# A change to a kernel

A Trainium2 kernel in raw Bass. Each change is traced through the code before it is run; then its result is given, and at the end why.

## The inputs

From the reference program:

~~~python
kernel_name = 'mk_macaron_d1_jaxref_r8_aa1f4d'
~~~

The reference program's inputs, by name, type and shape:

~~~text
L0_attn_x: float32 [4, 512, 256]
L0_attn_W_in: float32 [256, 256]
L0_attn_W_out: float32 [256, 256]
L0_attn_log_A: float32 [32, 8]
L0_attn_W_dt: float32 [32, 256]
L0_attn_b_dt: float32 [32]
L0_ffn_gate_w: float32 [16, 256]
L0_ffn_gate_b: float32 [16]
L0_ffn_w1_shared: float32 [256, 176]
L0_ffn_w2_shared: float32 [176, 256]
L0_ffn_w3_shared: float32 [256, 176]
L0_ffn_w1_routed: float32 [16, 256, 176]
L0_ffn_w2_routed: float32 [16, 176, 256]
L0_ffn_w3_routed: float32 [16, 256, 176]
~~~

## The kernel

This version passes the check below. Parts that the changes do not touch are left out, as marked.

~~~python
import concourse.bass as bass
from concourse import mybir
from contextlib import ExitStack
import numpy as np
B, T, D = 4, 512, 256
H = 176
NE, TOPK = 16, 4
HEADS = 32
P = 128
N = B * T
NT = N // P
DC = D // P
HC = H // 2
HB = H - P
HD = P + 64
NSLOT_MAX = (N * TOPK + NE * (P - 1)) // P
UN = 4
NS = NSLOT_MAX
NT_TE = -(-NS // UN) * UN
STEPS = NT + NS
LAG_X, LAG_H, LAG_T, LAG_Y = 0, 1, 2, 4
PE_UN = 2 * UN
NHD = 4
DVE_UP = (0, 1, 2, 3, 15)
POOL_UP = tuple(e for e in range(NE) if e not in DVE_UP)
SH_ENDS, SH_ALL = 10, NT + 1
CHAIN_HIGHS = {2: (7, 8), 3: (9, 10), 4: (11, 12), 5: (13,), 6: (14,)}
TERMS = TOPK + 1
LOADS_AFTER = (1, 4, 7, 10, 13)
EPS = 1e-5
W13 = DC * 2 * H
W2C = 2 * D
WE = W13 + W2C
GS = 2 * H + NE
WSH = DC * GS + W2C
MCH = 256
NMC = N // MCH
MT = MCH // P
M_LAG = 4
MAMBA_E = 12
MW = 3 * DC * D
UP_AGAIN = [sum(e >= MAMBA_E for e in u) for u in (DVE_UP, POOL_UP)]
SET_SIGMOID, SET_SQRT, SET_LN_EXP, SET_SILU = 2, 3, 6, 18
C_ID, C_TOK, C_IE, C_J128, C_ONE, C_GB, C_MB = 0, 128, 144, 160, 176, 177, 193
NCST = C_MB + 4
H_TRI, H_ONE, H_I128, H_INS = 0, 128, 256, 384
NHCST = 384 + NT_TE
def build(nc, x_d, w13r_d, w2r_d, w13s_d, w2s_d, wm_d, cst_d, hcst_d, out_d):
    f32, f32r, f16, i32, u32 = (mybir.dt.float32, mybir.dt.float32r, mybir.dt.float16,
                                mybir.dt.int32, mybir.dt.uint32)
    ALU = mybir.AluOpType
    ACT = mybir.ActivationFunctionType
    AX = mybir.AxisListType
    ds = bass.ds
    ctx = ExitStack()
    with ctx:
        def sb(name, shape, dt=f32):
            return ctx.enter_context(nc.sbuf_tensor(name, shape, dt))
        def sem(name):
            return ctx.enter_context(nc.semaphore(name))
        xn_dram = nc.dram_tensor("xn_scratch", (N, D), f32, kind="Internal").ap()
        sh_dram = nc.dram_tensor("shared_scratch", (N, D), f32, kind="Internal").ap()
        ys_dram = nc.dram_tensor("ys_scratch", (NS * P, D), f32, kind="Internal").ap()
        w_base = -(-nc.sbuf_base // 32) * 32
        w_routed = sb("w_routed", [P, NE, 2, WE], f32r)
        w_shared = sb("w_shared", [P, 2, WSH], f32r)
        raw_routed = [nc.alloc_sbuf_tensor_at(f"raw_routed{g}", [P, 2, 2, WE], f32, offset=w_base + g * 4 * WE * 4)
                      for g in range(NE // 2)]
        raw_shared = nc.alloc_sbuf_tensor_at("raw_shared", [P, 2, WSH], f32, offset=w_base + NE * 2 * WE * 4)
        mroom = nc.alloc_sbuf_tensor_at("mamba_room", [P, (NE - MAMBA_E) * 2 * WE], f32, offset=w_base + MAMBA_E * 2 * WE * 4)
        stage = [sb("stage0", [P, WSH]), sb("stage1", [P, WE])]
        xres = sb("xres", [P, NT, D])
        ring_r = sb("ring_r", [P, 2048], f32r)
        ring_f = sb("ring_f", [P, 2048])
        xT = [[ring_r[:, (b * 2 + h) * 256:(b * 2 + h + 1) * 256] for h in range(2)] for b in range(2)]
        hT = [[ring_r[:, 1024 + (b * 2 + h) * 256:1024 + (b * 2 + h + 1) * 256] for h in range(2)] for b in range(2)]
        xg = [ring_f[:, k * D:(k + 1) * D] for k in range(UN)]
        hid = [ring_f[:, 1024 + b * 2 * P:1024 + (b + 1) * 2 * P] for b in range(2)]
        up = [stage[1][:, 512 + b * H:512 + (b + 1) * H] for b in range(2)]
        yb = [ring_f[:, 1536 + b * D:1536 + (b + 1) * D] for b in range(2)]
        ring_h = ring_f[:, :].bitcast(f16)
        oh = ring_h[:, 2048:3072].rearrange("p (t k e) -> p t k e", t=NT, k=TOPK)
        prod = ring_f[:, 0:1024].rearrange("p (t k e) -> p t k e", t=NT, k=TOPK)
        pickA = [ring_h[:, b * 512:(b + 1) * 512].rearrange("p (k s) -> p k s", k=TOPK) for b in range(3)]
        picks = ([ring_h[:, 1536 + b * TOPK * NS:1536 + (b + 1) * TOPK * NS] for b in range(4)]
                 + [stage[0][:, 336 + b * TOPK * NS // 2:336 + (b + 1) * TOPK * NS // 2].bitcast(f16) for b in range(2)])
        pickB, pickS = ([picks[b].rearrange("p (k s) -> p k s", k=TOPK) for b in (h, h + 2, 4 + h)] for h in range(2))
        cst = sb("cst", [P, NCST])
        hcst = sb("hcst", [P, NHCST], f16)
        ident = cst[:, C_ID:C_ID + P]
        w2_shared = raw_shared[0:HC, 1, DC * GS:WSH]
        sh_out = [ring_f[:, 1536 + b * D:1536 + (b + 1) * D] for b in range(2)]
        hTs = [raw_shared[:, 0, DC * GS + b * 256:DC * GS + (b + 1) * 256] for b in range(2)] + [stage[1][:, 512:768]]
        lg = sb("lg", [P, NT, NE])
        lg_room = lg[:, :, :].rearrange("p t e -> p (t e)")
        stats = lg_room[:, 0:NT * 6].rearrange("p (t s) -> p t s", s=6)
        mv = lg_room[:, NT * 6:NT * 8].rearrange("p (t s) -> p t s", s=2)
        veps = lg_room[:, NT * 8:NT * 9]
        ntmp = lg_room[:, NT * 9:NT * 10]
        rstd = sb("rstd", [P, NT])
        nmr = sb("nmr", [P, NT])
        rt = [stage[0], stage[1]]
        si = sb("si", [P, NT * TOPK], i32)
        wk = sb("wk", [P, NT * TOPK])
        te = sb("te", [1, NT_TE], i32)
        tokidx = sb("tokidx", [P, NS], i32)
        nega = sb("nega", [P, DC])
        r0 = lambda a, b: rt[0][:, a:b]
        r1 = lambda a, b: rt[1][:, a:b]
        v8 = r0(0, 128).rearrange("p (t k) -> p t k", k=8)
        i8 = r0(128, 256).bitcast(u32).rearrange("p (t k) -> p t k", k=8)
        wsum = r0(320, 336)
        rawlg = r1(0, 256)
        gsum = r1(0, 256)
        gexc = r1(256, 512)
        cmpj = r1(768, 1024)
        ntl = r1(1040, 1056)
        tbx = r1(1072, 1088)
        off = r1(1088, 1104)
        ctd = r1(1104, 1120)
        teq = r1(1128, 1128 + NT_TE // 2).bitcast(f16)
        m_w = [stage[0][:, 0:512], stage[0][:, 512:1024], stage[1][:, 0:512]]
        m_xT = [mroom[:, b * 512:(b + 1) * 512] for b in range(2)]
        m_xp = mroom[:, 1024:1536]
        m_xn = [mroom[:, 1536 + b * 512:2048 + b * 512].rearrange("p (t d) -> p t d", t=MT) for b in range(2)]
        m_y = [mroom[:, 2560 + b * 512:3072 + b * 512] for b in range(2)]
        cg = [mroom[:, 3584 + b * TERMS * D:3584 + (b + 1) * TERMS * D].rearrange("p (k d) -> p k d", k=TERMS) for b in range(4)]
        xT4 = [[ring_r[:, (b * 2 + h) * 256:(b * 2 + h + 1) * 256] for h in range(2)] for b in range(4)]
        e15 = raw_routed[NE // 2 - 1][:, 1, :, :].rearrange("p h w -> p (h w)")
# ... lines 130 to 135 left out
        pb = [ctx.enter_context(nc.psum_tensor(f"bank{i}", [P, 512], f32)) for i in range(8)]
        q_xT, q_xp, q_z, q_y = pb[0:2], pb[2:5], pb[5:7], pb[7]
        p_xT, p_h, p_hT, p_y = pb[0:2], pb[2:4], pb[4:6], pb[6:8]
        p_xA, p_hA = pb[0:2] + pb[6:8], pb[2:6]
        p_hS, p_yS = [pb[7], pb[2], pb[4], pb[5]], [pb[6], pb[3]]
        p_sig, p_exc, p_slot = pb[1][:, 256:512], pb[1][:, 256:512], pb[1][:, 0:256]
        p_if4, p_rw = pb[1][:, 0:64], pb[1][:, 64:80]
        p_cnt, p_ntl, p_ctl = pb[1][:, 128:144], pb[1][:, 144:160], pb[1][:, 160:176]
        p_ctc = pb[1][:, 176:177]
        p_slotf, p_si, p_loi, p_hii = (pb[0][:, k * 64:(k + 1) * 64] for k in range(4))
        p_si, p_loi, p_hii = p_si.bitcast(i32), p_loi.bitcast(i32), p_hii.bitcast(i32)
        p_pre, p_tot, p_tok, p_te = (pb[0][:, 0:NT * NE], pb[0][:, NT * NE:2 * NT * NE], pb[1][:, 0:NS],
                                     pb[1][0:1, 128:128 + NT_TE])
        s_cst = sem("constants_loaded")
        s_hcst = sem("half_constants_loaded")
        s_x = [sem(f"x_loaded{i}") for i in range(4)]
        s_wsh = sem("shared_up_loaded")
        s_wsd = sem("shared_down_loaded")
        s_cs = [sem(f"shared_fetched{b}") for b in range(4)]
        s_sw = [sem(f"shared_written{b}") for b in range(2)]
        s_hs = sem("shared_hidden_turned")
# ... lines 157 to 182 left out
        s_y = sem("y_sums")
        s_yo = sem("y_out")
        s_yw = [sem(f"y_written{b}") for b in range(2)]
        s_sig = sem("sigmoid_ready")
# ... lines 187 to 189 left out
        s_pkb = sem("pick_tiles_ready")
        s_pka = sem("pick_slots_ready")
        s_pkd = sem("picks_used")
        s_te = sem("tile_ends_ready")
        s_ted = sem("tile_experts_summed")
        s_rt = sem("tile_experts_ready")
        s_ti = sem("token_indices_ready")
        s_cg = [[sem(f"combine_gathered{b}_{q}") for q in range(TOPK)] for b in range(4)]
        s_cd = sem("combined")
        s_dv = sem("dve_chain")
        s_fin = sem("layer_done")
        s_out = sem("out_written")
        m_s = {n: sem("m_" + n) for n in ("var", "ln", "r0", "scale", "xn", "xt", "xin", "xp", "xps", "z",
                                          "abs", "relu", "exp", "log", "sp", "a", "scan", "y", "res", "neg")}
        def tiles_of(k, ring):
            return -(-(NS - k) // ring)
        def highs(f, e):
            return e - NHD + 1 if f == 0 else NE - NHD + e - MAMBA_E + 1
        def term(f, t, q):
            pair = f * NT * TERMS + (t // 2) * 2 * TERMS
            return pair + (t % 2 * TERMS + q if tile_by_tile(f, t // 2) else 2 * q + t % 2) + 1
        def tile_by_tile(f, pair):
            return f == 1 or pair == NT // 2 - 1
        def staggered(stages):
            for s in range(NMC + M_LAG):
                for lag, stage_of in stages:
                    if 0 <= s - lag < NMC:
                        stage_of(s - lag)
        block = ctx.enter_context(nc.Block())
        def step(i, c, count, stages):
            for lag, stage in stages:
                if isinstance(i, int) and not 0 <= c - lag < count:
                    continue
                stage(i, c - lag)
# ... lines 224 to 234 left out
        def picked(t):
            return SH_ENDS + (t + 1) * (SH_ALL - SH_ENDS) // NT
        @block.sync
        def _(sp):
# ... lines 239 to 246 left out
            def load_experts(g):
                e = slice(2 * g, 2 * g + 2)
                sp.dma_start(raw_routed[g][:, :, 1, 0:W13], w13r_d[e].rearrange("e p c -> p e c")).then_inc(s_we[g], 16)
                sp.dma_start(raw_routed[g][:, :, 1, W13:WE], w2r_d[e].rearrange("e p c -> p e c")
                             ).then_inc(s_we[g], 16)
            def load_late(e):
                lo = raw_routed[e // 2][:, e % 2, 1, :]
                sp.dma_start(lo[:, 0:W13], w13r_d[e]).then_inc(s_wf[e - MAMBA_E], 16)
                sp.dma_start(lo[:, W13:WE], w2r_d[e]).then_inc(s_wf[e - MAMBA_E], 16)
            def xn_out(f, t):
                sp.wait_ge(s_xn, f * NT + t + 1)
                sp.dma_start(xn_dram[t * P:(t + 1) * P, :], xg[t % UN]).then_inc(s_xw[t % UN], 16)
            def y_out(f, i, c):
                j = i * UN + c
                sp.wait_ge(s_yo, f * STEPS + NT + j + 1)
                sp.dma_start(ys_dram[ds(j * P, P), :], yb[c % 2]).then_inc(s_yw[c % 2], 16)
            def shared_out(f, t):
                sp.wait_ge(s_yo, f * STEPS + t + 1)
                sp.dma_start(sh_dram[t * P:(t + 1) * P, :], sh_out[t % 2]).then_inc(s_sw[t % 2], 16)
            def shared_in(f, t):
                if t >= 4:
                    sp.wait_ge(s_cd, term(f, t - 4, TERMS - 1))
                sp.dma_start(cg[t % 4][:, TOPK, :], sh_dram[t * P:(t + 1) * P, :]).then_inc(s_cs[t % 4], 16)
            for f in range(2):
                if f == 1:
                    sp.wait_ge(m_s["res"], NMC)
                for t in range(NT):
                    xn_out(f, t)
                    if f == 0 and t in LOADS_AFTER:
                        load_experts(LOADS_AFTER.index(t))
                if f == 0:
                    load_experts(len(LOADS_AFTER))
                for e in range(MAMBA_E, NE - 1):
                    load_late(e)
                for t in range(6):
                    shared_out(f, t)
                sp.wait_ge(s_ht, f * STEPS + 8)
                load_late(NE - 1)
                for t in range(6, NT):
                    shared_out(f, t)
                for k in range(UN):
                    y_out(f, 0, k)
                if f == 0:
                    sp.wait_ge(s_rt, 1)
                    sp.dma_start(stage[0][:, 0:1024], wm_d[:, 0:1024]).then_inc(s_wm, 16)
                    sp.dma_start(stage[1][:, 0:512], wm_d[:, 1024:MW]).then_inc(s_wm, 16)
                with sp.Fori(1, NS // UN) as i:
                    for k in range(UN):
                        y_out(f, i, k)
                for j in range(NS // UN * UN, NS):
                    y_out(f, 0, j)
                for b in range(2):
                    sp.wait_ge(s_sw[b], 16 * (NT // 2) * (f + 1))
                for t in range(NT if f == 0 else 4):
                    shared_in(f, t)
            o_v = out_d.rearrange("(t p) d -> p t d", p=P)
            for t in range(NT):
                sp.wait_ge(s_cd, term(1, t, TERMS - 1))
                sp.dma_start(o_v[:, t:t + 1, :], xres[:, t:t + 1, :]).then_inc(s_out, 16)
                if t + 4 < NT:
                    shared_in(1, t + 4)
            sp.wait_ge(s_out, 16 * NT)
        @block.gpsimd
        def _(pool):
            def low(e, rows, cols):
                return pool.tensor_tensor(w_routed[0:rows, e, 1, cols], raw_routed[e // 2][0:rows, e % 2, 1, cols],
                                          w_routed[0:rows, e, 0, cols].bitcast(f32), ALU.subtract)
            def low_expert(f, e):
                if f == 0 and e < NHD:
                    pool.wait_ge(s_whd, e + 1)
                else:
                    pool.wait_ge(s_whi, highs(f, e))
                low(e, P, slice(W13, WE)).then_inc(s_wlo, 1)
                if e in POOL_UP:
                    low(e, P, slice(0, W13)).then_inc(s_wlo, 1)
            def norm(f, t):
                if f == 0 and t in (0, 4):
                    pool.wait_ge(s_nm, t // 4 + 1)
                if f == 1 and t == 0:
                    pool.wait_ge(s_nm, 3)
                if f == 1 or t >= UN:
                    pool.wait_ge(s_xt, f * STEPS + t - UN + 1)
                    pool.wait_ge(s_xw[t % UN], 16 * (f * (NT // UN) + t // UN))
                pool.tensor_scalar(xg[t % UN], xres[:, t, :], rstd[:, t:t + 1], nmr[:, t:t + 1], ALU.mult, ALU.add
                                   ).then_inc(s_xn, 1)
            def gather(f, j):
                if j >= UN:
                    pool.wait_ge(s_xt, f * STEPS + NT + j - UN + 1)
                pool.indirect_dma_start(xg[j % UN], None, xn_dram,
                                        bass.IndirectOffsetOnAxis(ap=tokidx[:, j:j + 1], axis=0)
                                        ).then_inc(s_g[j % UN], 16)
            def combine(f, t):
                if t >= 4:
                    pool.wait_ge(s_cd, term(f, t - 4, TERMS - 1))
                for q in range(TOPK):
                    n = t * TOPK + q
                    pool.indirect_dma_start(cg[t % 4][:, q, :], None, ys_dram,
                                            bass.IndirectOffsetOnAxis(ap=si[:, n:n + 1], axis=0)
                                            ).then_inc(s_cg[t % 4][q], 16)
            for f in range(2):
                for t in range(NT):
                    norm(f, t)
                for e in range(0 if f == 0 else MAMBA_E, NE):
                    low_expert(f, e)
                pool.wait_ge(s_ti, f + 1)
                for k in range(UN):
                    pool.wait_ge(s_xw[k], 16 * (NT // UN) * (f + 1))
                for j in range(NS):
                    gather(f, j)
                for b in range(2):
                    pool.wait_ge(s_yw[b], 16 * tiles_of(b, 2) * (f + 1))
                for t in range(NT):
                    combine(f, t)
        @block.scalar
        def _(act):
            def table(n):
                act.add_instruction(mybir.InstLoadActFuncSet(
                    name=nc.get_next_instruction_name(), act_func_set_id=n, engine=mybir.EngineType.Activation))
            def high_up(f, e):
                if e < MAMBA_E:
                    act.wait_ge(s_we[e // 2], 32)
                else:
                    act.wait_ge(s_wf[e - MAMBA_E], 32 * (f + 1))
                if e == NE - 1:
                    act.wait_ge(s_ht, f * STEPS + NT - 2)
                act.activation(w_routed[:, e, 0, 0:W13], raw_routed[e // 2][:, e % 2, 1, 0:W13], ACT.Copy)
            def high_down(e):
                act.activation(w_routed[:, e, 0, W13:WE], raw_routed[e // 2][:, e % 2, 1, W13:WE], ACT.Copy
                               ).then_inc(s_whi, 1)
            def high_expert(f, e):
                high_up(f, e)
                high_down(e)
            def deviation(n, tt):
                act.wait_ge(s_ln, n + 1)
                act.activation(rstd[:, tt], rstd[:, tt], ACT.Sqrt).then_inc(s_sd, 1)
            def act_x(base):
                def stage(i, c):
                    n, b = base + i * UN + c, c % 2
                    act.wait_ge(s_xt, n + 1)
                    act.wait_ge(s_h, n - 1)
                    act.activation(xT[b][0], p_xT[b][:, 0:DC * P], ACT.Copy).then_inc(s_xhi, 1)
                return stage
            def act_ht(base):
                def stage(i, c):
                    n, b = base + i * UN + c, c % 2
                    act.wait_ge(s_ht, n + 1)
                    act.wait_ge(s_y, n - 1)
                    act.activation(hT[b][0], p_hT[b][:, 0:2 * P], ACT.Copy).then_inc(s_hhi, 1)
                return stage
            def act_first(base):
                def stage(i, c):
                    n, b = base + i * UN + c, c % 2
                    act.wait_ge(s_h, n + 1)
                    act.wait_ge(s_ht, n - 1)
                    act.activation(up[b], p_h[b][:, H:2 * H], ACT.Copy).then_inc(s_a, 1)
                return stage
            def act_slot_out(f, base):
                def stage(i, c):
                    b = c % 2
                    act.wait_ge(s_y, base + i * UN + c + 1)
                    if not (isinstance(i, int) and i * UN + c < 2):
                        act.wait_ge(s_yw[b], 16 * (f * tiles_of(b, 2) + i * (UN // 2) + c // 2))
                    act.activation(yb[b], p_y[b][:, 0:D], ACT.Copy).then_inc(s_yo, 1)
                return stage
            def act_silu(base):
                def stage(i, c):
                    act.wait_ge(s_m, base + i * UN + c + 1)
                    act.activation(hid[c % 2][:, 0:HD + HB], hid[c % 2][:, 0:HD + HB], ACT.Silu).then_inc(s_s, 1)
                return stage
            def xs_high(f, t):
                act.wait_ge(s_xt, f * STEPS + t + 1)
                if t >= 4:
                    act.wait_ge(s_h, f * STEPS + t - 3)
                act.activation(xT4[t % 4][0], p_xA[t % 4][:, 0:DC * P], ACT.Copy).then_inc(s_xhi, 1)
            def silu(f, t):
                act.wait_ge(s_h, f * STEPS + t + 1)
                act.activation(hidk[t], p_hA[t % 4][:, 0:H], ACT.Silu).then_inc(s_a, 1)
            def logits(f, t):
                act.wait_ge(s_h, f * STEPS + t + 1)
                act.activation(rawlg[:, t * NE:(t + 1) * NE], p_hA[t % 4][:, 2 * H:GS], ACT.Copy).then_inc(s_lg, 1)
            def copy_hidden(f, n):
                act.wait_ge(s_ht, f * STEPS + n + 1)
                if n >= 3:
                    act.wait_ge(s_y, f * STEPS + n - 2)
                act.activation(hTs[n % 3][0:HC, :], p_hS[n % 4][0:HC, 0:2 * P], ACT.Copy).then_inc(s_hs, 1)
            def evict(f, t):
                act.wait_ge(s_y, f * STEPS + t + 1)
                if t >= 2:
                    act.wait_ge(s_sw[t % 2], 16 * (f * (NT // 2) + t // 2))
                act.activation(sh_out[t % 2], p_yS[t % 2][:, 0:D], ACT.Copy, scale=0.5).then_inc(s_yo, 1)
            def shared_step(f, n):
                if n < NT:
                    copy_hidden(f, n)
                evict(f, n - 2)
            def scale_pick(f, t):
                act.wait_ge(s_pkb, f * NT + t + 1)
                if t >= 3:
                    act.wait_ge(s_pkd, f * NT + t - 2)
                act.activation(pickS[t % 3], pickB[t % 3], ACT.Copy, scale=cst[:, C_TOK + t:C_TOK + t + 1]
                               ).then_inc(s_pk, 1)
            table(SET_SQRT)
            for f in range(2):
# ... lines 449 to 499 left out
                if f == 0:
                    act.wait_ge(s_y, STEPS)
                    table(SET_LN_EXP)
                    act.activation(nega[:, :], cst[:, C_MB:C_MB + DC], ACT.Exp).then_inc(m_s["neg"], 1)
                    act.wait_ge(m_s["neg"], 1)
                    act.activation(nega[:, :], nega[:, :], ACT.Copy, scale=-1.0).then_inc(m_s["neg"], 1)
                    act.wait_ge(m_s["neg"], 2)
                    def root(c):
                        tt = slice(c * MT, (c + 1) * MT)
                        act.wait_ge(m_s["var"], c + 1)
                        act.activation(rstd[:, tt], veps[:, tt], ACT.Ln).then_inc(m_s["ln"], 1)
                        act.wait_ge(m_s["ln"], c + 1)
                        act.activation(rstd[:, tt], rstd[:, tt], ACT.Exp, scale=-0.5).then_inc(m_s["r0"], 1)
# ... lines 513 to 521 left out
                    def x_in(c):
                        act.wait_ge(m_s["xt"], c + 1)
                        if c >= 2:
                            act.wait_ge(m_s["xp"], c - 1)
                        act.activation(m_xT[c % 2], q_xT[c % 2][:, :], ACT.Copy).then_inc(m_s["xin"], 1)
                    def xp_in(c):
                        act.wait_ge(m_s["xp"], c + 1)
                        if c >= 1:
                            act.wait_ge(m_s["z"], c)
                        act.activation(m_xp, q_xp[c % 3][:, :], ACT.Copy).then_inc(m_s["xps"], 1)
                    def logarithm(c):
                        b = c % 2
# ... lines 534 to 546 left out
                    def decay(c):
                        act.wait_ge(m_s["sp"], c + 1)
                        for q in range(DC):
                            qs = slice(q * MCH, (q + 1) * MCH)
                            last = act.activation(m_t[c % 2][:, qs], m_t[c % 2][:, qs], ACT.Exp,
                                                  scale=nega[:, q:q + 1])
                        last.then_inc(m_s["a"], 1)
# ... lines 554 to 556 left out
        def _(dve):
            chain = [0]
            def link(ins):
                chain[0] += 1
                ins.then_inc(s_dv, 1)
                dve.wait_ge(s_dv, chain[0])
            def mark(ins):
                chain[0] += 1
                ins.then_inc(s_dv, 1)
                return chain[0]
            def statistics(t):
                return dve.bn_stats(stats[:, t, :], xres[:, t, :])
            def variances(first, end):
                for t in range(first, end):
                    last = dve.bn_aggr(mv[:, t, :], stats[:, t, :])
                link(last)
                dve.tensor_scalar(rstd[:, first:end], mv[:, first:end, 1], EPS, None, ALU.add).then_inc(s_ln, 1)
            def scales(n, first, end):
                tt = slice(first, end)
                dve.wait_ge(s_sd, n + 1)
                link(dve.reciprocal(rstd[:, tt], rstd[:, tt]))
                dve.scalar_tensor_tensor(nmr[:, tt], mv[:, tt, 0], -1.0, rstd[:, tt], ALU.mult, ALU.mult
                                         ).then_inc(s_nm, 1)
            def dve_x(base):
                def stage(i, c):
                    b = c % 2
                    dve.wait_ge(s_xhi, base + i * UN + c + 1)
                    dve.tensor_tensor(xT[b][1], p_xT[b][:, 0:DC * P], xT[b][0].bitcast(f32),
                                      ALU.subtract).then_inc(s_xlo, 1)
                return stage
            def dve_ht(f):
                def stage(i, c):
                    b = c % 2
                    dve.wait_ge(s_hhi, f * NS + i * UN + c + 1)
                    dve.tensor_tensor(hT[b][1][:, 0:P], p_hT[b][:, 0:P], hT[b][0][:, 0:P].bitcast(f32), ALU.subtract)
                    rest = hT[b][0][64:P, P:2 * P]
                    dve.tensor_tensor(rest, p_hT[b][64:P, P:2 * P], rest.bitcast(f32), ALU.subtract).then_inc(s_hlo, 1)
                return stage
            def dve_product(base):
                def stage(i, c):
                    b = c % 2
                    dve.wait_ge(s_a, base + i * UN + c + 1)
                    dve.tensor_tensor(hid[b][:, HD:HD + HB], p_h[b][:, P:H], up[b][:, P:H], ALU.mult)
                    dve.tensor_tensor(hid[b][:, 0:H], p_h[b][:, 0:H], up[b], ALU.mult).then_inc(s_m, 1)
                return stage
            def xs_low(f, t):
                dve.wait_ge(s_xhi, f * STEPS + t + 1)
                dve.tensor_tensor(xT4[t % 4][1], p_xA[t % 4][:, 0:DC * P], xT4[t % 4][0].bitcast(f32), ALU.subtract
                                  ).then_inc(s_xlo, 1)
            def product(f, t):
                dve.wait_ge(s_a, f * STEPS + t + 1)
                dve.tensor_tensor(hidk[t], p_hA[t % 4][:, H:2 * H], hidk[t], ALU.mult).then_inc(s_m, 1)
            def high_expert(e):
                dve.wait_ge(s_we[e // 2], 32)
                dve.tensor_copy(w_routed[:, e, 0, 0:W13], raw_routed[e // 2][:, e % 2, 1, 0:W13])
                dve.tensor_copy(w_routed[:, e, 0, W13:WE], raw_routed[e // 2][:, e % 2, 1, W13:WE]
                                ).then_inc(s_whd, 1)
            def low_up(f, e):
                if f == 0 and e < NHD:
                    dve.wait_ge(s_whd, e + 1)
                else:
                    dve.wait_ge(s_whi, highs(f, e))
                up = slice(0, W13)
                dve.tensor_tensor(w_routed[:, e, 1, up], raw_routed[e // 2][:, e % 2, 1, up],
                                  w_routed[:, e, 0, up].bitcast(f32), ALU.subtract).then_inc(s_wla, 1)
# ... lines 622 to 642 left out
            def route_weights(f):
                v4 = v8[:, :, 0:TOPK]
                link(dve.tensor_reduce(wsum, v4, AX.X, ALU.add))
                link(dve.reciprocal(p_rw, wsum))
                dve.scalar_tensor_tensor(wk[:, :].rearrange("p (t k) -> p t k", k=TOPK), v4, 0.5,
                                         p_rw.unsqueeze(2).broadcast_to((P, NT, TOPK)), ALU.mult, ALU.mult)
            def route_slots(f):
# ... lines 650 to 673 left out
                for k in range(UN):
                    dve.wait_ge(s_xw[k], 16 * (NT // UN) * (f + 1))
                link(dve.tensor_tensor(prod, oh, sl.unsqueeze(2).broadcast_to((P, NT, TOPK, NE)), ALU.mult))
                link(dve.tensor_reduce(p_slotf, prod.rearrange("p t k e -> p (t k) e"), AX.X, ALU.add))
                dve.tensor_copy(si[:, :], p_slotf).then_inc(s_te, 1)
                link(dve.tensor_copy(p_si, p_slotf))
                dve.tensor_single_scalar(p_loi, p_si, P - 1, ALU.bitwise_and)
                link(dve.tensor_single_scalar(p_hii, p_si, 7, ALU.logical_shift_right))
            def pick(f, t):
                if t >= 3:
                    dve.wait_ge(s_pkd, f * NT + t - 2)
                q = slice(t * TOPK, (t + 1) * TOPK)
                dve.tensor_tensor(pickB[t % 3], hcst[:, H_INS:H_INS + NS].unsqueeze(1).broadcast_to((P, TOPK, NS)),
                                  p_hii[:, q].unsqueeze(2).broadcast_to((P, TOPK, NS)), ALU.is_equal).then_inc(s_pkb, 1)
                dve.tensor_tensor(pickA[t % 3], hcst[:, H_I128:H_I128 + P].unsqueeze(1).broadcast_to((P, TOPK, P)),
                                  p_loi[:, q].unsqueeze(2).broadcast_to((P, TOPK, P)), ALU.is_equal).then_inc(s_pka, 1)
            def route_end(f):
                dve.wait_ge(s_ted, f + 1)
                dve.wait_ge(s_pkd, (f + 1) * NT)
                dve.tensor_copy(tokidx[:, :], p_tok).then_inc(s_ti, 1)
                dve.tensor_scalar(te[:, :], p_te, float(NE - 1), None, ALU.min).then_inc(s_rt, 1)
                for b in range(2):
                    dve.memset(hid[b][:, H:HD], 0.0)
                    dve.memset(hid[b][:, HD + HB:2 * P], 0.0)
            def combine(f, i, c):
                def add(q, b):
                    t = i * 4 + 2 * c + b
                    xr = xres[:, ds(t, 1), :].rearrange("p o d -> p (o d)")
                    buf = cg[2 * c + b]
                    if q:
                        pair = f * NT * TERMS + (i * 2 + c) * 2 * TERMS
                        dve.wait_ge(s_cd, pair + (b * TERMS + q if by_tile else 2 * (q - 1) + b + 1))
                    if q == 0:
                        dve.wait_ge(s_cs[2 * c + b], 16 * (f * (NT // 4) + i + 1))
                        dve.tensor_tensor(xr, xr, buf[:, TOPK, :], ALU.add).then_inc(s_cd, 1)
                    else:
                        dve.wait_ge(s_cg[2 * c + b][q - 1], 16 * (f * (NT // 4) + i + 1))
                        dve.scalar_tensor_tensor(xr, buf[:, q - 1, :], wk[:, ds(t * TOPK + q - 1, 1)], xr,
                                                 ALU.mult, ALU.add).then_inc(s_cd, 1)
                by_tile = f == 1 or tile_by_tile(f, i * 2 + c)
                if by_tile:
                    for b in range(2):
                        for q in range(TERMS):
                            add(q, b)
                else:
                    for b in range(2):
                        dve.wait_ge(s_cg[2 * c + b][TOPK - 1], 16 * (f * (NT // 4) + i + 1))
                    for q in range(TERMS):
                        for b in range(2):
                            add(q, b)
            def quarter(q):
                dve.wait_ge(s_x[q], 16)
                for t in range(4 * q, 4 * q + 4):
                    last = statistics(t)
                return last
            def shared_up():
                dve.wait_ge(s_shi, 1)
                up = slice(0, DC * GS)
                dve.tensor_tensor(w_shared[:, 1, up], raw_shared[:, 1, up], w_shared[:, 0, up].bitcast(f32),
                                  ALU.subtract).then_inc(s_slo, 1)
            for f in range(2):
                base = f * STEPS
                if f == 0:
                    link(quarter(0))
                    variances(0, 4)
                    scales(0, 0, 4)
# ... lines 740 to 774 left out
                else:
                    newton = [0]
                    def combined(c):
# ... lines 778 to 785 left out
                        tt = slice(c * MT, (c + 1) * MT)
                        dve.tensor_scalar(veps[:, tt], mv[:, tt, 1], EPS, None, ALU.add).then_inc(m_s["var"], 1)
                    def newton_step(n):
                        def stage_of(c):
# ... lines 790 to 807 left out
                    def softplus(c):
                        dve.wait_ge(m_s["log"], c + 1)
                        dve.tensor_tensor(m_t[c % 2], m_t[c % 2], m_r[c % 2], ALU.add).then_inc(m_s["sp"], 1)
                    def scan(c):
                        dve.wait_ge(m_s["a"], c + 1)
# ... lines 813 to 822 left out
                    def residual(c):
                        dve.wait_ge(m_s["y"], c + 1)
                        xr = xres[:, c * MT:(c + 1) * MT, :]
                        dve.tensor_tensor(xr, xr, q_y[:, :].rearrange("p (t d) -> p t d", t=MT), ALU.add
                                          ).then_inc(m_s["res"], 1)
                    def next_statistics(c):
                        dve.wait_ge(m_s["res"], c + 1)
                        for t in range(c * MT, (c + 1) * MT):
                            last = statistics(t)
                        if c == NMC - 1:
                            link(last)
# ... lines 834 to 839 left out
        def _(pe):
            def mm3(out, pairs):
                terms = [(a, b) for (a0, a1, b0, b1) in pairs for a, b in ((a0, b0), (a1, b0), (a0, b1))]
                for q, (a, b) in enumerate(terms):
                    last = pe.matmul(out, a, b, start=(q == 0), stop=(q == len(terms) - 1))
                return last
            e_reg = [[pe.alloc_register(f"expert{g}_{k}") for k in range(UN)] for g in range(2)]
            def pe_experts(i, c):
                if c % UN == 0:
                    pe.reg_load(e_reg[c // UN % 2], te[0:1, ds(i * PE_UN + c, UN)])
            def routed_weights(c):
                e = pe.snap(e_reg[c // UN % 2][c % UN], min_val=0, max_val=NE - 1)
                return lambda rows, h, a, m: w_routed[0:rows, ds(e, 1), h, a:a + m]
            def pe_x(f, base):
                def stage(i, c):
                    b, k = c % 2, c % UN
                    pe.wait_ge(s_g[k], 16 * (f * tiles_of(k, UN) + i * (PE_UN // UN) + c // UN + 1))
                    if isinstance(i, int) and c < 2:
                        pe.wait_ge(s_xlo, base + c - 1)
                    for q in range(DC):
                        last = pe.transpose(p_xT[b][:, q * P:(q + 1) * P], xg[k][:, q * P:(q + 1) * P], ident)
                    last.then_inc(s_xt, 1)
                return stage
            def pe_hidden(base):
                def stage(i, c):
                    n, b = base + i * PE_UN + c, c % 2
                    w = routed_weights(c)
                    pe.wait_ge(s_xlo, n + 1)
                    if isinstance(i, int) and c < 2:
                        pe.wait_ge(s_m, n - 1)
                    mm3(p_h[b][:, 0:2 * H], [(xT[b][0][:, q * P:(q + 1) * P], xT[b][1][:, q * P:(q + 1) * P],
                                              w(P, 0, q * 2 * H, 2 * H), w(P, 1, q * 2 * H, 2 * H)) for q in range(DC)]
                        ).then_inc(s_h, 1)
                return stage
            def pe_out(f, base):
                def stage(i, c):
                    n, b = base + i * PE_UN + c, c % 2
                    w = routed_weights(c)
                    pe.wait_ge(s_hlo, f * NS + i * PE_UN + c + 1)
                    pe.wait_ge(s_yo, n - 1)
                    hi, lo = hT[b]
                    for q, (a, v) in enumerate([(hi[:, 0:P], w(P, 0, W13, D)),
                                                (lo[:, 0:P], w(P, 0, W13, D)),
                                                (hi[:, 0:P], w(P, 1, W13, D)),
                                                (hi[:, P:2 * P], w(P, 0, W13 + D, D)),
                                                (hi[:, P:2 * P], w(P, 1, W13 + D, D))]):
                        last = pe.matmul(p_y[b][:, 0:D], a, v, start=(q == 0), stop=(q == 4))
                    last.then_inc(s_y, 1)
                return stage
            def pe_ht(f, base):
                def stage(i, c):
                    n, b = base + i * PE_UN + c, c % 2
                    pe.wait_ge(s_s, f * NS + i * PE_UN + c + 1)
                    if f == 1 and isinstance(i, int) and c < 2:
                        pe.wait_ge(s_hlo, NS + c - 1)
                    pe.transpose(p_hT[b][:, 0:P], hid[b][:, 0:P], ident)
                    pe.transpose(p_hT[b][:, P:2 * P], hid[b][:, P:2 * P], ident
                                 ).then_inc(s_ht, 1)
                return stage
            def turn_x(f, t):
                pe.wait_ge(s_xn, f * NT + t + 1)
                if t >= 4:
                    pe.wait_ge(s_xlo, f * STEPS + t - 3)
                for q in range(DC):
                    last = pe.transpose(p_xA[t % 4][:, q * P:(q + 1) * P], xg[t % UN][:, q * P:(q + 1) * P], ident)
                last.then_inc(s_xt, 1)
            def hidden(f, t):
                pe.wait_ge(s_xlo, f * STEPS + t + 1)
                if t >= 4:
                    pe.wait_ge(s_m, f * STEPS + t - 3)
                    pe.wait_ge(s_lg, f * NT + t - 3)
                b = t % 4
# ... lines 912 to 914 left out
            def turn_hidden(f, n):
                if n == 0:
                    pe.wait_ge(s_xlo, f * STEPS + NT)
                if n < 4:
                    pe.wait_ge(s_m, f * STEPS + (1, 13, 15, 16)[n])
                else:
                    pe.wait_ge(s_hs, f * NT + n - 3)
# ... lines 922 to 924 left out
            def shared_out(f, t):
                pe.wait_ge(s_hs, f * NT + t + 1)
                if t == 1:
                    pe.wait_ge(s_m, f * STEPS + NT - 2)
                if t >= 2:
                    pe.wait_ge(s_yo, f * STEPS + t - 1)
                if f == 0 and t == 0:
                    pe.wait_ge(s_wsd, 16)
                for q in range(2):
                    last = pe.matmul(p_yS[t % 2][:, 0:D], hTs[t % 3][0:HC, q * P:(q + 1) * P],
                                     w2_shared[:, q * D:(q + 1) * D], start=(q == 0), stop=(q == 1))
                last.then_inc(s_y, 1)
            def shared_step(f, n):
                if n < NT:
                    turn_hidden(f, n)
                shared_out(f, n - 1)
# ... lines 941 to 947 left out
                last.then_inc(s_cum, 1)
            def tile_experts(f):
                pe.wait_ge(s_te, f + 1)
                pe.matmul(p_te, hcst[0:NE, H_ONE:H_ONE + 1], teq[0:NE, :], start=True, stop=True).then_inc(s_ted, 1)
            def pick(f, t):
                pe.wait_ge(s_pka, f * NT + t + 1)
                pe.wait_ge(s_pk, f * NT + t + 1)
                for k in range(TOPK):
                    last = pe.matmul(p_tok, pickA[t % 3][:, k, :], pickS[t % 3][:, k, :],
                                     start=(t == 0 and k == 0), stop=(t == NT - 1 and k == TOPK - 1))
                last.then_inc(s_pkd, 1)
            pe.wait_ge(s_cst, 16)
            for f in range(2):
                base = f * STEPS
                for s in range(NT + 2):
                    if s < NT:
                        turn_x(f, s)
                    if f == 0 and s == 2:
                        pe.wait_ge(s_slo, 1)
                    if s >= 2:
# ... lines 968 to 977 left out
                for t in range(NT):
                    pick(f, t)
                    for n in range(picked(t - 1), picked(t)):
                        shared_step(f, n)
                pe.wait_ge(s_yo, base + NT)
                pe.wait_ge(s_rt, f + 1)
                pe.wait_ge(s_wla, len(DVE_UP) + f * UP_AGAIN[0])
# ... lines 985 to 999 left out
                    def by_channel(out, m, src):
                        for e in range(DC):
                            for q in range(DC):
                                last = pe.matmul(out[:, e * MCH:(e + 1) * MCH],
                                                 m_w[m][:, q * D + e * P:q * D + (e + 1) * P],
                                                 src[:, q * MCH:(q + 1) * MCH], start=(q == 0), stop=(q == DC - 1))
                        return last
                    def inputs(c):
                        pe.wait_ge(m_s["xin"], c + 1)
                        if c >= 3:
                            pe.wait_ge(m_s["scan"], c - 2)
                        by_channel(q_xp[c % 3], 0, m_xT[c % 2]).then_inc(m_s["xp"], 1)
                    def step_sizes(c):
                        pe.wait_ge(m_s["xps"], c + 1)
                        if c >= 2:
                            pe.wait_ge(m_s["abs"], c - 1)
                        by_channel(q_z[c % 2], 1, m_xp).then_inc(m_s["z"], 1)
# ... lines 1017 to 1021 left out
                            for q in range(DC):
                                last = pe.matmul(q_y[:, u * D:(u + 1) * D],
                                                 m_y[c % 2][:, q * MCH + u * P:q * MCH + (u + 1) * P],
                                                 m_w[2][:, q * D:(q + 1) * D], start=(q == 0), stop=(q == DC - 1))
                        last.then_inc(m_s["y"], 1)
                    staggered([(2, inputs), (2, step_sizes), (1, turn), (3, outputs)])
def _constants():
    c = np.zeros((P, NCST), np.float32)
    c[:, C_ID:C_ID + P] = np.eye(P)
    c[:, C_TOK:C_TOK + NT] = np.arange(NT)[None, :] * P + np.arange(P)[:, None]
    c[:, C_IE:C_IE + NE] = np.arange(NE)
    c[:, C_J128:C_J128 + 16] = np.arange(16) * P
    c[:, C_ONE] = 1.0
    h = np.zeros((P, NHCST), np.float16)
    h[:, H_TRI:H_TRI + P] = np.triu(np.ones((P, P)), 1)
    h[:, H_ONE:H_ONE + P] = 1.0
    h[:, H_I128:H_I128 + P] = np.arange(P)
    h[:, H_INS:H_INS + NT_TE] = np.arange(NT_TE)
    return c, h
def kernel(**inputs):
    import concourse.bacc as bacc
    from concourse.bass_utils import run_bass_kernel_spmd
    a = {k: np.asarray(v) for k, v in inputs.items()}
    w13 = np.concatenate([a["L0_ffn_w1_routed"], a["L0_ffn_w3_routed"]], axis=2)
    w13r = np.ascontiguousarray(w13.reshape(NE, DC, P, 2 * H).transpose(0, 2, 1, 3)).reshape(NE, P, W13)
    w2r = np.zeros((NE, P, 2, D), np.float32)
    w2r[:, :, 0] = a["L0_ffn_w2_routed"][:, 0:P]
    w2r[:, 0:HB, 1] = w2r[:, 64:64 + HB, 1] = a["L0_ffn_w2_routed"][:, P:H]
# ... lines 1050 to 1066 left out
    args = [nc.dram_tensor(k, v.shape, mybir.dt.from_np(v.dtype), kind="ExternalInput").ap()
            for k, v in arrays.items()]
    out = nc.dram_tensor("out", (N, D), mybir.dt.float32, kind="ExternalOutput").ap()
# ... lines 1070 to 1073 left out
~~~

## The check

Each version is built for the chip and then run in the instruction-level simulator with its race detector on. The run must end, and the outputs must be finite and agree with the reference within bounds. A version can fail by a data race, a semaphore race, a deadlock, NaN or inf, wrong values, a read of memory that it has not written, or a refusal by the build. The simulator fills memory that was never written with NaN and refuses most reads of bytes that still belong to an earlier tile.

## Change 1, to the kernel above

~~~diff
--- before.py
+++ after.py
@@ -26,6 +26,8 @@
 SH_ENDS, SH_ALL = 10, NT + 1
 CHAIN_HIGHS = {2: (7, 8), 3: (9, 10), 4: (11, 12), 5: (13,), 6: (14,)}
 TERMS = TOPK + 1
+SCATTER = (1,)
+LAG_S = 6
 LOADS_AFTER = (1, 4, 7, 10, 13)
 EPS = 1e-5
 W13 = DC * 2 * H
@@ -61,6 +63,7 @@
         xn_dram = nc.dram_tensor("xn_scratch", (N, D), f32, kind="Internal").ap()
         sh_dram = nc.dram_tensor("shared_scratch", (N, D), f32, kind="Internal").ap()
         ys_dram = nc.dram_tensor("ys_scratch", (NS * P, D), f32, kind="Internal").ap()
+        yt_dram = [nc.dram_tensor(f"token_rows{f}", (N * TOPK, D), f32, kind="Internal").ap() for f in range(2)]
         w_base = -(-nc.sbuf_base // 32) * 32
         w_routed = sb("w_routed", [P, NE, 2, WE], f32r)
         w_shared = sb("w_shared", [P, 2, WSH], f32r)
@@ -78,6 +81,7 @@
         hid = [ring_f[:, 1024 + b * 2 * P:1024 + (b + 1) * 2 * P] for b in range(2)]
         up = [stage[1][:, 512 + b * H:512 + (b + 1) * H] for b in range(2)]
         yb = [ring_f[:, 1536 + b * D:1536 + (b + 1) * D] for b in range(2)]
+        yb4 = yb + [stage[0][:, b * D:(b + 1) * D] for b in range(2)]
         ring_h = ring_f[:, :].bitcast(f16)
         oh = ring_h[:, 2048:3072].rearrange("p (t k e) -> p t k e", t=NT, k=TOPK)
         prod = ring_f[:, 0:1024].rearrange("p (t k e) -> p t k e", t=NT, k=TOPK)
@@ -104,12 +108,14 @@
         wk = sb("wk", [P, NT * TOPK])
         te = sb("te", [1, NT_TE], i32)
         tokidx = sb("tokidx", [P, NS], i32)
+        rowidx = sb("rowidx", [P, NS], i32)
         nega = sb("nega", [P, DC])
         r0 = lambda a, b: rt[0][:, a:b]
         r1 = lambda a, b: rt[1][:, a:b]
         v8 = r0(0, 128).rearrange("p (t k) -> p t k", k=8)
         i8 = r0(128, 256).bitcast(u32).rearrange("p (t k) -> p t k", k=8)
         wsum = r0(320, 336)
+        rowf = r1(880, 880 + NS)
         rawlg = r1(0, 256)
         gsum = r1(0, 256)
         gexc = r1(256, 512)
@@ -144,6 +150,7 @@
         p_ctc = pb[1][:, 176:177]
         p_slotf, p_si, p_loi, p_hii = (pb[0][:, k * 64:(k + 1) * 64] for k in range(4))
         p_si, p_loi, p_hii = p_si.bitcast(i32), p_loi.bitcast(i32), p_hii.bitcast(i32)
+        p_row = [pb[0][:, 256 + k * NS:256 + (k + 1) * NS] for k in range(3)] + [pb[1][:, 256:256 + NS]]
         p_pre, p_tot, p_tok, p_te = (pb[0][:, 0:NT * NE], pb[0][:, NT * NE:2 * NT * NE], pb[1][:, 0:NS],
                                      pb[1][0:1, 128:128 + NT_TE])
         s_cst = sem("constants_loaded")
@@ -196,6 +203,9 @@
         s_ti = sem("token_indices_ready")
         s_cg = [[sem(f"combine_gathered{b}_{q}") for q in range(TOPK)] for b in range(4)]
         s_cd = sem("combined")
+        s_ri = sem("row_indices_ready")
+        s_ysc = [sem(f"y_scattered{b}") for b in range(4)]
+        s_cr = [sem(f"token_rows_loaded{b}") for b in range(4)]
         s_dv = sem("dve_chain")
         s_fin = sem("layer_done")
         s_out = sem("out_written")
@@ -267,6 +277,10 @@
                 if t >= 4:
                     sp.wait_ge(s_cd, term(f, t - 4, TERMS - 1))
                 sp.dma_start(cg[t % 4][:, TOPK, :], sh_dram[t * P:(t + 1) * P, :]).then_inc(s_cs[t % 4], 16)
+            def rows_in(f, t):
+                if f in SCATTER:
+                    sp.dma_start(cg[t % 4][:, 0:TOPK, :], yt_dram[f][t * P * TOPK:(t + 1) * P * TOPK, :]
+                                 .rearrange("(p k) d -> p k d", k=TOPK)).then_inc(s_cr[t % 4], 16)
             for f in range(2):
                 if f == 1:
                     sp.wait_ge(m_s["res"], NMC)
@@ -284,27 +298,38 @@
                 load_late(NE - 1)
                 for t in range(6, NT):
                     shared_out(f, t)
-                for k in range(UN):
+                for k in range(UN if f not in SCATTER else 0):
                     y_out(f, 0, k)
                 if f == 0:
+                    if f in SCATTER:
+                        sp.wait_ge(s_yo, NT + NS)
+                        for b in range(4):
+                            sp.wait_ge(s_ysc[b], 16 * tiles_of(b, 4))
                     sp.wait_ge(s_rt, 1)
                     sp.dma_start(stage[0][:, 0:1024], wm_d[:, 0:1024]).then_inc(s_wm, 16)
                     sp.dma_start(stage[1][:, 0:512], wm_d[:, 1024:MW]).then_inc(s_wm, 16)
-                with sp.Fori(1, NS // UN) as i:
-                    for k in range(UN):
-                        y_out(f, i, k)
-                for j in range(NS // UN * UN, NS):
-                    y_out(f, 0, j)
+                if f not in SCATTER:
+                    with sp.Fori(1, NS // UN) as i:
+                        for k in range(UN):
+                            y_out(f, i, k)
+                    for j in range(NS // UN * UN, NS):
+                        y_out(f, 0, j)
                 for b in range(2):
                     sp.wait_ge(s_sw[b], 16 * (NT // 2) * (f + 1))
+                if f in SCATTER:
+                    sp.wait_ge(s_yo, (f + 1) * STEPS)
+                    for b in range(4):
+                        sp.wait_ge(s_ysc[b], 16 * tiles_of(b, 4) * (SCATTER.index(f) + 1))
                 for t in range(NT if f == 0 else 4):
                     shared_in(f, t)
+                    rows_in(f, t)
             o_v = out_d.rearrange("(t p) d -> p t d", p=P)
             for t in range(NT):
                 sp.wait_ge(s_cd, term(1, t, TERMS - 1))
                 sp.dma_start(o_v[:, t:t + 1, :], xres[:, t:t + 1, :]).then_inc(s_out, 16)
                 if t + 4 < NT:
                     shared_in(1, t + 4)
+                    rows_in(1, t + 4)
             sp.wait_ge(s_out, 16 * NT)
         @block.gpsimd
         def _(pool):
@@ -335,6 +360,11 @@
                 pool.indirect_dma_start(xg[j % UN], None, xn_dram,
                                         bass.IndirectOffsetOnAxis(ap=tokidx[:, j:j + 1], axis=0)
                                         ).then_inc(s_g[j % UN], 16)
+            def scatter(f, j):
+                pool.wait_ge(s_yo, f * STEPS + NT + j + 1)
+                pool.indirect_dma_start(yt_dram[f], bass.IndirectOffsetOnAxis(ap=rowidx[:, j:j + 1], axis=0),
+                                        yb4[j % 4], None, bounds_check=N * TOPK - 1, oob_is_err=False
+                                        ).then_inc(s_ysc[j % 4], 16)
             def combine(f, t):
                 if t >= 4:
                     pool.wait_ge(s_cd, term(f, t - 4, TERMS - 1))
@@ -351,6 +381,15 @@
                 pool.wait_ge(s_ti, f + 1)
                 for k in range(UN):
                     pool.wait_ge(s_xw[k], 16 * (NT // UN) * (f + 1))
+                if f in SCATTER:
+                    for j in range(NS + LAG_S):
+                        if j < NS:
+                            gather(f, j)
+                        if j == LAG_S:
+                            pool.wait_ge(s_ri, SCATTER.index(f) + 1)
+                        if j >= LAG_S:
+                            scatter(f, j - LAG_S)
+                    continue
                 for j in range(NS):
                     gather(f, j)
                 for b in range(2):
@@ -404,6 +443,11 @@
                 def stage(i, c):
                     b = c % 2
                     act.wait_ge(s_y, base + i * UN + c + 1)
+                    if f in SCATTER:
+                        if not (isinstance(i, int) and c < 4):
+                            act.wait_ge(s_ysc[c % 4], 16 * (SCATTER.index(f) * tiles_of(c % 4, 4) + i + c // 4))
+                        act.activation(yb4[c % 4], p_y[b][:, 0:D], ACT.Copy).then_inc(s_yo, 1)
+                        return
                     if not (isinstance(i, int) and i * UN + c < 2):
                         act.wait_ge(s_yw[b], 16 * (f * tiles_of(b, 2) + i * (UN // 2) + c // 2))
                     act.activation(yb[b], p_y[b][:, 0:D], ACT.Copy).then_inc(s_yo, 1)
@@ -692,6 +736,12 @@
                 dve.wait_ge(s_pkd, (f + 1) * NT)
                 dve.tensor_copy(tokidx[:, :], p_tok).then_inc(s_ti, 1)
                 dve.tensor_scalar(te[:, :], p_te, float(NE - 1), None, ALU.min).then_inc(s_rt, 1)
+                if f in SCATTER:
+                    link(dve.tensor_scalar(rowf, p_row[0], -1.0, None, ALU.add))
+                    link(dve.scalar_tensor_tensor(rowf, p_row[1], 2.0, rowf, ALU.mult, ALU.add))
+                    link(dve.scalar_tensor_tensor(rowf, p_row[2], 3.0, rowf, ALU.mult, ALU.add))
+                    link(dve.scalar_tensor_tensor(rowf, p_row[3], 4.0, rowf, ALU.mult, ALU.add))
+                    dve.scalar_tensor_tensor(rowidx[:, :], p_tok, 4.0, rowf, ALU.mult, ALU.add).then_inc(s_ri, 1)
                 for b in range(2):
                     dve.memset(hid[b][:, H:HD], 0.0)
                     dve.memset(hid[b][:, HD + HB:2 * P], 0.0)
@@ -707,7 +757,10 @@
                         dve.wait_ge(s_cs[2 * c + b], 16 * (f * (NT // 4) + i + 1))
                         dve.tensor_tensor(xr, xr, buf[:, TOPK, :], ALU.add).then_inc(s_cd, 1)
                     else:
-                        dve.wait_ge(s_cg[2 * c + b][q - 1], 16 * (f * (NT // 4) + i + 1))
+                        if f not in SCATTER:
+                            dve.wait_ge(s_cg[2 * c + b][q - 1], 16 * (f * (NT // 4) + i + 1))
+                        elif q == 1:
+                            dve.wait_ge(s_cr[2 * c + b], 16 * (SCATTER.index(f) * (NT // 4) + i + 1))
                         dve.scalar_tensor_tensor(xr, buf[:, q - 1, :], wk[:, ds(t * TOPK + q - 1, 1)], xr,
                                                  ALU.mult, ALU.add).then_inc(s_cd, 1)
                 by_tile = f == 1 or tile_by_tile(f, i * 2 + c)
@@ -716,7 +769,7 @@
                         for q in range(TERMS):
                             add(q, b)
                 else:
-                    for b in range(2):
+                    for b in range(2 if f not in SCATTER else 0):
                         dve.wait_ge(s_cg[2 * c + b][TOPK - 1], 16 * (f * (NT // 4) + i + 1))
                     for q in range(TERMS):
                         for b in range(2):
@@ -955,6 +1008,9 @@
                 for k in range(TOPK):
                     last = pe.matmul(p_tok, pickA[t % 3][:, k, :], pickS[t % 3][:, k, :],
                                      start=(t == 0 and k == 0), stop=(t == NT - 1 and k == TOPK - 1))
+                    if f in SCATTER:
+                        last = pe.matmul(p_row[k], pickA[t % 3][:, k, :], pickB[t % 3][:, k, :],
+                                         start=(t == 0), stop=(t == NT - 1))
                 last.then_inc(s_pkd, 1)
             pe.wait_ge(s_cst, 16)
             for f in range(2):
~~~

### Trace

1. The hunks in order.
- `SCATTER = (1,)`, `LAG_S = 6`: only the second pass (f=1) uses the new path.
- `yt_dram`: two DRAM tensors of 8192 rows by 256.
- `yb4`: `yb` plus `stage[0]` columns 0:512.
- `rowidx` in SBUF, 79 int32 per partition; `rowf` in `stage[1]` 880:959.
- `p_row`: three views in bank 0, columns 256:493, and one in bank 1, columns 256:335.
- Semaphores `s_ri`, `s_ysc[4]`, `s_cr[4]`.
- sync: `rows_in`; `y_out` dropped for f=1; waits on `s_yo` and `s_ysc` before the loads.
- gpsimd: `scatter`, interleaved with `gather`, and no `combine` for f=1.
- scalar: `act_slot_out` writes `yb4[c % 4]` and waits `s_ysc`.
- vector: `route_end` builds `rowidx`; `combine` waits `s_cr`.
- tensor: `pick` adds four `p_row` matmuls per tile.

2. Sizes. NS = (8192 + 16·127)//128 = 10224//128 = 79. `p_row[2]` ends at 256 + 237 = 493, under 512. `p_row[3]` ends at 335 in bank 1, clear of `p_tok` (0:79) and `p_te` (128:208). `rowf` 880:959 lies inside `cmpj` (768:1024) and does not meet `ntl`, which starts at 1040. `rowidx` adds 316 bytes per partition; the full total cannot be formed from the printed lines. Shapes agree: [P, NS] everywhere.

3. `rowf` meaning. A slot filled by choice k of token n gives `p_row[k]` = 1 and `p_tok` = n, so the chain yields -1 + (k+1) + 4n = 4n + k. An empty slot gives -1, which `bounds_check` with `oob_is_err=False` is evidently meant to drop. The largest row is 8191, exact in fp32. Each VectorE instruction with a PSUM operand takes just one tensor from PSUM, the other being `rowf` in SBUF, so the one-PSUM-input rule is kept.

4. Slot output buffers. For slot j, scalar writes `yb4[j % 4]` and gpsimd scatters it after `s_yo` reaches STEPS + NT + j + 1. At j = 4 the wait is `s_ysc[0]` ≥ 16·(0 + 0 + 1) = 16 if c = 4 within i = 0, or i = 1, c = 0: the same number. At j = 78, buffer 2, the need is 19 earlier scatters, 16·19, and `i + c // 4` gives 19. `tiles_of(b, 4)` is 20, 20, 20, 19, so the totals that sync awaits are met. The picks in `stage[0]` 336:652 overlap `yb4[2]` and `yb4[3]`, but their readers end before routed outputs exist: PE issues all picks before any routed matmul, and the first write waits on `s_y`. This closes.

5. Gather and scatter on one queue. `gather(f, j)` for j ≥ 4 waits `s_xt` of slot j-4. The scatter of slot j-6 waits for its output after gather j has been issued. Could gpsimd starve the tensor pipeline? The lags printed are 0, 1, 2, 4, so output j-6 needs input tiles up to about j-2 if the pipeline runs in lockstep; those gathers are already issued. The `pipeline` body is left out, but no cycle shows. `s_ri` is awaited at j = 6 with value 1, and `route_end` gives one increment.

6. Accumulation flags. Each of `p_row[0]`, `p_row[1]`, `p_row[2]` has `start=(t == 0)`, and all three share bank 0. The Trainium skill (PSUM) states that a `first_mm` matmul clears the written bits of the whole 2 KiB bank on the quadrants it writes, not only its own columns. Running t = 0: k=0 starts `p_tok` (bank 1) and `p_row[0]` (bank 0); k=1 starts `p_row[1]` and clears the bits of `p_row[0]`; k=2 clears both; k=3 adds to `p_tok`, then starts `p_row[3]` in bank 1 and clears the bits of `p_tok`.

At t = 1, `p_tok` with k=0 finds its bits clear and overwrites all 79 columns, so tile 0's token numbers are lost. `p_row[0]` and `p_row[1]` overwrite likewise; `p_row[2]` and `p_row[3]` keep theirs. Slots of tokens 0..127 then gather token 0, and their rows come out as -1, 2 or 3. Hence `yt_dram[1]` rows for tokens 1..127 are never written, and `rows_in(1, 0)` loads them. If the run gets so far, that load meets unwritten NaN. This is a certain fault in the numbers.

7. Who else touches bank 0 during `pick`? The vector `pick` reads `p_hii[:, q]` and `p_loi[:, q]`, which are `pb[0]` columns 192:256 and 128:192. Before the change the tensor `pick` wrote only `p_tok` in bank 1, so the two engines were in different banks. Now `pe.matmul(p_row[k], ...)` for k = 0..2 writes bank 0.

What orders them? Tensor waits `s_pka` and `s_pk` ≥ NT + t + 1, which orders it after the vector's `pick(t)` only. Vector waits `s_pkd` just for `t >= 3`, and then for t - 2. So for tensor t = 0, vector `pick(1)` and `pick(2)` have no wait either way. In a middle trip, tensor t = 7 runs against vector `pick(8)`, which needs `s_pkd` ≥ 16 + 6, meaning pick 5 finished: `pick(8)` and `pick(9)` stay unordered with the writes of tile 7. At the end, tensor t = 14 is unordered with vector `pick(15)`.

Both use all 128 partitions, so every quadrant is shared. The PSUM page names a TensorE write against a VectorE read of one bank and quadrant a `PSUM_COLLISION` even at disjoint columns, and says the hardware neither arbitrates nor stalls. No line closes this.

8. End of routing. `route_end` increments `s_ti` after copying `tokidx`, and `s_rt` after `te`; only then does it read `p_row[0..3]` and `p_tok` again. The `s_ti` increment releases `gather`, `s_g` then releases `pe_x`, which transposes into `p_xT[0]` and `p_xT[1]`, columns 0:256 of banks 0 and 1. Slot 1's transpose covers `p_tok` (bank 1, 0:79), the operand of the last `rowidx` instruction.

The printed tensor waits are `s_yo`, `s_rt`, `s_wla`, `s_g` and `s_xlo`; none is `s_ri`. Whether `s_wla` ≥ 6 happens to follow `route_end` depends on where vector issues `low_up(1, 15)`, which is left out. If it comes earlier, this is a second unordered pair, on the same bytes.

9. `combine`. `s_cr[2 * c + b]` is awaited at 16·(i + 1), one load of four rows per tile. The reuse of `cg[t % 4]` is guarded: `rows_in` for t ≥ 4 follows `shared_in`'s `s_cd` wait on the same queue. This closes.

10. Weighing. Step 7's conflict arises during the second pass's picks, on accesses that no semaphore separates for any tile but the last. Step 6's lost sums are certain, but begin with `p_row[1]`'s start, after the first `p_row[0]` write. Step 8 adds a possible further race. The race is met first, so the forecast is that the detector reports unordered tensor and vector accesses in PSUM bank 0.

Verdict before the run: it fails with a data race (chance of passing: 3 in 100).

### Result

The version failed with a data race.

~~~text
PsumBankConflict: PSUM bank conflict (core 0): PE WRITE(bank0) and the earlier DVE READ(bank0) both use PSUM bank 0, partitions 0-31, and nothing orders them: the earlier instruction is DVE instruction #898 and engine PE is only synchronized with DVE instructions through #894.
Prior Instruction I-3925 : DVE TensorTensor out=[dt.float16@ring_f_set+1024:[[4096, 128], [1, 512]]] in=[dt.float16@hcst_set+256:[[464, 128], [0, 4], [1, 128]], dt.int32@bank0_set+136:[[512, 128], [1, 4], [0, 128]]] op=AluOpType.is_equal  update:S[pick_slots_ready]++1
Current Instruction I-6414 :  PE Matmult out=[dt.float32@bank0_set+256:[[512, 128], [1, 79]]] in=[dt.float16@ring_f_set+1536:[[4096, 128], [1, 79]], dt.float16@ring_f_set:[[4096, 128], [1, 128]]] start_tensor_calc=True stop_tensor_calc=False tile_size=(128, 128) tile_position=(0, 0) 
~~~

## Trying a fix

Step 7 found it: PE I-6414 starts `p_row[0]` for tile 0 at bank 0 column 256; DVE #898 is `pick(2)`, reading `p_loi` at column 136, while PE knows DVE only through #894. All rows belong in bank 1 under one start, with step 8's late reads moved earlier.

~~~diff
--- before.py
+++ after.py
@@ -151,7 +151,7 @@
         p_slotf, p_si, p_loi, p_hii = (pb[0][:, k * 64:(k + 1) * 64] for k in range(4))
         p_si, p_loi, p_hii = p_si.bitcast(i32), p_loi.bitcast(i32), p_hii.bitcast(i32)
-        p_row = [pb[0][:, 256 + k * NS:256 + (k + 1) * NS] for k in range(3)] + [pb[1][:, 256:256 + NS]]
+        p_row = [pb[1][:, (k + 1) * NS:(k + 2) * NS] for k in range(TOPK)]
         p_pre, p_tot, p_tok, p_te = (pb[0][:, 0:NT * NE], pb[0][:, NT * NE:2 * NT * NE], pb[1][:, 0:NS],
-                                     pb[1][0:1, 128:128 + NT_TE])
+                                     pb[1][0:1, 5 * NS:5 * NS + NT_TE])
         s_cst = sem("constants_loaded")
         s_hcst = sem("half_constants_loaded")
@@ -735,6 +735,4 @@
                 dve.wait_ge(s_ted, f + 1)
                 dve.wait_ge(s_pkd, (f + 1) * NT)
-                dve.tensor_copy(tokidx[:, :], p_tok).then_inc(s_ti, 1)
-                dve.tensor_scalar(te[:, :], p_te, float(NE - 1), None, ALU.min).then_inc(s_rt, 1)
                 if f in SCATTER:
                     link(dve.tensor_scalar(rowf, p_row[0], -1.0, None, ALU.add))
@@ -743,4 +741,6 @@
                     link(dve.scalar_tensor_tensor(rowf, p_row[3], 4.0, rowf, ALU.mult, ALU.add))
                     dve.scalar_tensor_tensor(rowidx[:, :], p_tok, 4.0, rowf, ALU.mult, ALU.add).then_inc(s_ri, 1)
+                dve.tensor_copy(tokidx[:, :], p_tok).then_inc(s_ti, 1)
+                dve.tensor_scalar(te[:, :], p_te, float(NE - 1), None, ALU.min).then_inc(s_rt, 1)
                 for b in range(2):
                     dve.memset(hid[b][:, H:HD], 0.0)
@@ -1011,5 +1011,5 @@
                     if f in SCATTER:
                         last = pe.matmul(p_row[k], pickA[t % 3][:, k, :], pickB[t % 3][:, k, :],
-                                         start=(t == 0), stop=(t == NT - 1))
+                                         start=False, stop=(t == NT - 1))
                 last.then_inc(s_pkd, 1)
             pe.wait_ge(s_cst, 16)
~~~

Bank 1 then holds `p_tok` 0:79, four rows 79:395 and `p_te` 395:475, under 512, while the picks read bank 0. Only the first `p_tok` matmul clears bits, so every row overwrites once and then adds. `s_ti` now follows the row reads. Risks: a left-out use of the moved `p_te` columns, the dropping of index -1, and faults in the left-out pipeline that the race hid. A pass is more likely than not. Chance of passing: 68 in 100.

The patched version stopped with an error in the simulator.

~~~text
RuntimeError: I-6607: start=False matmul into bank1 outside an open accumulation group in that PSUM bank (none started, already stopped, or the data belongs to another group): missing start=True?
~~~

### A second try, on top of the first

The first try's patch fell short: the race on bank 0 is no longer reported, but the single group in bank 1 ends too soon. Its flags were `start=False, stop=(t == NT - 1)`, so at t = 15 the k = 0 matmul into `p_row[0]` stops the group. The next matmul, into `p_tok` with k = 1, has `start=False` and finds the bank's group closed. Counting from I-6414 over 15 tiles of ten instructions and six shared steps of seven, that matmul is likely I-6607; the seven rests on a left-out body. `p_tok` would likewise stop before `p_row[3]`. One start serves all five outputs, so they need one stop, on the last matmul issued: `p_row[3]` of the last tile. In the first pass `p_tok` is alone and keeps its own stop.

~~~diff
--- before.py
+++ after.py
@@ -1008,8 +1008,9 @@
                 for k in range(TOPK):
                     last = pe.matmul(p_tok, pickA[t % 3][:, k, :], pickS[t % 3][:, k, :],
-                                     start=(t == 0 and k == 0), stop=(t == NT - 1 and k == TOPK - 1))
+                                     start=(t == 0 and k == 0),
+                                     stop=(t == NT - 1 and k == TOPK - 1 and f not in SCATTER))
                     if f in SCATTER:
                         last = pe.matmul(p_row[k], pickA[t % 3][:, k, :], pickB[t % 3][:, k, :],
-                                         start=False, stop=(t == NT - 1))
+                                         start=False, stop=(t == NT - 1 and k == TOPK - 1))
                 last.then_inc(s_pkd, 1)
             pe.wait_ge(s_cst, 16)
~~~

The first `p_tok` matmul opens the group and the last `p_row[3]` matmul closes it, with no stop between, so no later matmul falls outside it. `route_end` reads only after `s_pkd`, which that last matmul raises. The stop changes no sums. Risks remain in a reader that wants a stop on its own columns, in the dropping of index -1, and in waits of the left-out pipeline; a pass is still likelier than not. Chance of passing: 72 in 100.

The patched version passed the check.

The pass bears out one group in bank 1 with one start and one stop, and row -1 does no harm there; it was not run on a chip. The patch cures the fault and keeps the scatter path. It adds an order: in the second pass `s_ti` and `s_rt` now follow the row arithmetic. No run tested that reordering alone. The count that led to I-6607 rested on a guess at left-out lines of `turn_hidden`.

## Why change 1 failed

The same vector reads stand in the passing kernel. There the tensor `pick` wrote only `p_tok` in bank 1, so disjoint banks protected them.

The deciding rule is on the Trainium skill's PSUM page and the message applies it: two engines in one bank × 32-partition quadrant need an order. That page measured TensorE writes against VectorE reads raising `PSUM_COLLISION`, with wrong data, even at disjoint columns, so on a chip the results are at risk wherever the accesses overlap in time.

The second message shows a rule of the simulator for matmuls like these, all on 128 partitions: a `start=False` matmul needs an open accumulation group in its bank, and a stop on any columns closes that bank's group. On the chip, by the same page, the last-matmul flag has no observable effect. So the second try, which changes only stops, answers the simulator's rule alone; the move of the rows to bank 1 in the first try is what removes the race.

The trace in hindsight. Step 7 decided it: "for tensor t = 0, vector `pick(1)` and `pick(2)` have no wait either way".

Step 4 is false in "overlap `yb4[2]` and `yb4[3]`": `yb4[2]` is `stage[0]` 0:256, and 336:652 meets only `yb4[3]` (256:512). Step 9 is false in "one load of four rows per tile": it carries P·TOPK = 512 rows, four per partition.

Step 6's fault was never reached in a run. The patched version removes it: its `p_row` matmuls use `start=False`, after `p_tok` alone has cleared bank 1 for the picks.

Step 5 rested on the left-out `pipeline`, and the pass shows no deadlock there. Step 8 rested on the left-out `low_up` placement. The patched version reads the rows before it raises `s_ti`.

To carry over. When a matmul target is added to a PSUM bank, list what other engines read or write anywhere in that bank and quadrant, and check that semaphores order them in both directions across the buffer ring's run-ahead, even where columns are disjoint. Where sums on disjoint columns are open at once in one bank and quadrant, give them one start, on the first matmul; the simulator also wants their one stop on the last.
